# A change to a kernel

A Trainium2 kernel in raw Bass. Each change is traced through the code before it is run; then its result is given, and at the end why.

## The inputs

From the reference program:

~~~python
kernel_name = 'mk_xattn_ffn_d1_seqx_r8_e41e6f'
_drawn_inputs = setup_inputs
def setup_inputs(seed: int=0):
    np.random.seed(seed)
    _w = jnp.asarray
    def _rec_inputs():
        import jax
        import jax.numpy as jnp
        _rk = jax.random.key(seed)
        x = 7.22e-05 + 1 * jax.random.normal(jax.random.fold_in(_rk, 1), (32, 64, 256), jnp.float32)
        _lenS = 64 - jax.random.randint(jax.random.fold_in(_rk, 7), (32,), 0, max(1, 64 // 4) + 1, jnp.int32)
        _lenS2 = 64 - jax.random.randint(jax.random.fold_in(_rk, 8), (32,), 0, max(1, 64 // 4) + 1, jnp.int32)
        _ctx_2048P = jax.random.normal(jax.random.fold_in(_rk, 11), (32, 16, 256), jnp.float32)
        _ctx_2048c = jax.random.dirichlet(jax.random.fold_in(_rk, 511), 0.3 * jnp.ones((16,), jnp.float32), (32, 64))
        _ctx_2048t = jnp.einsum('bsk,bkd->bsd', _ctx_2048c, _ctx_2048P)
        _ctx_2048t = _ctx_2048t * jax.lax.rsqrt(jnp.mean(jnp.square(_ctx_2048t)) + 1e-12) * 0.953939
        ctx_2048 = 4.13588e-05 + 0.999923 * (_ctx_2048t + 0.3 * jax.random.normal(jax.random.fold_in(_rk, 611), (32, 64, 256), jnp.float32))
        return (x, ctx_2048)
    x, ctx_2048 = _rec_inputs()
    def _L0_xattn_setup():
        import jax, jax.numpy as jnp
        import numpy as np
        N_HEAD = 8
        key = jax.random.key(seed)
        k1, k2, k3 = jax.random.split(key, 3)
        b, d, m = (4, 128, 256)
        c, n = (128, 256)
        q = jax.random.normal(k1, (b, d, m), dtype=jnp.float32)
        k = jax.random.normal(k2, (d // d * b, d, n), dtype=jnp.float32).reshape(b, d, n)
        v = jax.random.normal(k3, (b, c, n), dtype=jnp.float32)
        return {'q': q, 'k': k, 'v': v}
    _L0_xattn_all = _L0_xattn_setup()
    _L0_xattn_in = {k: v for k, v in _L0_xattn_all.items() if k in ()}
    del _L0_xattn_all
    def _L0_ffn_setup():
        import jax, jax.numpy as jnp
        import numpy as np
        NUM_EXPERTS = 8
        TOP_K = 2
        EMB = 256
        MLP = 512
        B, S = (4, 128)
        key = jax.random.key(seed)
        ks = jax.random.split(key, 5)
        scale_x = 1.0
        return {'x': jax.random.normal(ks[0], (B, S, EMB), dtype=jnp.float32), 'gate_kernel': jax.random.normal(ks[1], (EMB, NUM_EXPERTS), dtype=jnp.float32) / np.sqrt(EMB), 'w0_kernel': jax.random.normal(ks[2], (NUM_EXPERTS, EMB, MLP), dtype=jnp.float32) / np.sqrt(EMB), 'w1_kernel': jax.random.normal(ks[3], (NUM_EXPERTS, EMB, MLP), dtype=jnp.float32) / np.sqrt(EMB), 'wo_kernel': jax.random.normal(ks[4], (NUM_EXPERTS, MLP, EMB), dtype=jnp.float32) / np.sqrt(MLP)}
    _L0_ffn_all = _L0_ffn_setup()
    _L0_ffn_in = {k: v for k, v in _L0_ffn_all.items() if k in ('gate_kernel', 'w0_kernel', 'w1_kernel', 'wo_kernel')}
    del _L0_ffn_all
    return {'x': x, 'ctx_2048': ctx_2048, 'L0_ffn_gate_kernel': _L0_ffn_in['gate_kernel'], 'L0_ffn_w0_kernel': _L0_ffn_in['w0_kernel'], 'L0_ffn_w1_kernel': _L0_ffn_in['w1_kernel'], 'L0_ffn_wo_kernel': _L0_ffn_in['wo_kernel']}
def setup_inputs(seed=0):
    import zlib
    import numpy as np
    out = dict(_drawn_inputs(seed))
    spreads = {}
    factors = {}
    for name, (base, spread) in spreads.items():
        noise = np.random.default_rng([zlib.crc32(name.encode()), seed]).standard_normal(out[name].shape)
        drawn = base * np.exp(spread * noise) if base else spread * noise
        out[name] = jnp.asarray(drawn.astype(out[name].dtype))
    for name, factor in factors.items():
        out[name] = (out[name] * factor).astype(out[name].dtype)
    return out
~~~

## The kernel

This version passes the check below. Parts that the changes do not touch are left out, as marked.

~~~python
import concourse.bass as bass
from concourse import mybir
from contextlib import ExitStack
def xattn_ffn_kernel(nc, x, ctx_in, gate_w, w0, w1, wo, out):
    f32 = mybir.dt.float32
    f16 = mybir.dt.float16
    bf16 = mybir.dt.bfloat16
    i32 = mybir.dt.int32
    u32 = mybir.dt.uint32
    ALU = mybir.AluOpType
    ACT = mybir.ActivationFunctionType
    AX = mybir.AxisListType
    P = 128
    B, S, M = x.shape
    HD = 8
    T = B * S // P
    ST = T // 2
    G = P // HD
    PAIRS = G // 2
    EPS = 1e-5
    SCALE = float(HD) ** -0.5
    QPARTS, KPARTS = 2, 3
    HR = QPARTS * KPARTS * HD
    MXP = 2
    ROWS = HR + MXP
    IMG = 64 + HR
    MXSCALE = 2.0 ** 14
    LEAD = 16
    TURN = 2
    STEPS = T * PAIRS
    PTN = 8
    EXPS = 3
    BW = 64
    SLOT_OF_Q = (1, 3, 2, 0)
    WINDOW = ((9, 36), (45, 63), (18, 45), (0, 9))
    E, _, F = w0.shape
    TOPK = 2
    KC, FC = M // P, F // P
    NT = B * S * TOPK // P + E - 1
    PAY = 3
    WSCALE = 2.0 ** 12
    W_LOADS = 3 * E
    UNITS = ST + 1
    unit_tiles = [(2 * m, 2 * m + 1) for m in range(ST - 2)] + [(T - 2,), (T - 4, T - 3), (T - 1,)]
    rows_at = {(2 * m + 5, 1): m for m in range(ST - 3)}
    logits_at = {(2 * m + 5, 3): m for m in range(ST - 3)}
    rows_at[T - 2, 5] = ST - 3
    logits_at[T - 2, 7] = ST - 3
    tile_order = [t for tiles in unit_tiles for t in tiles]
    top_before = [2 * sum(len(tiles) for tiles in unit_tiles[:n]) for n in range(UNITS)]
    slots = {}
    for g in range(ST):
        slots["v", g] = len(slots)
    for P_ in range(-LEAD, STEPS):
        t, p = P_ // PAIRS, P_ % PAIRS
        if P_ >= 0:
            slots["exp", P_, 0] = len(slots)
            slots["exp", P_, 1] = len(slots)
        if p == TURN and 0 <= t + 1 < T:
            slots["max", t + 1] = len(slots)
        if (t, p) in rows_at:
            slots["rows", rows_at[t, p]] = len(slots)
        if (t, p) in logits_at:
            slots["logits", logits_at[t, p]] = len(slots)
    for n in range(ST - 2, UNITS):
        slots["rows", n] = len(slots)
        slots["logits", n] = len(slots)
    ctx = ExitStack()
    with ctx:
        def sb(name, shape, dt=f32):
            return ctx.enter_context(nc.sbuf_tensor(name, shape, dt))
        def sem(name):
            return ctx.enter_context(nc.semaphore(name))
        def tile_of(a, t):
            rows = a.rearrange("b r m -> (b r) m")[P * t:P * t + P]
            return rows.rearrange("(p hd) m -> hd p m", p=PAIRS)
        x_rows = x.rearrange("(s u c) r m -> s (c r) u m", u=2, c=2)
        q_img = nc.dram_tensor("q_img", [3, IMG, PAIRS * 2 * M], f16).ap()
        k_img = nc.dram_tensor("k_img", [3, IMG, PAIRS * 2 * M], bf16).ap()
        acc = nc.dram_tensor("acc", [ST, P, 2, 2 * M], f32).ap()
        rden = nc.dram_tensor("rden", [ST, G, 2 * M], f32).ap()
        xacc = out.rearrange("b r m -> (b r) m")
        ROW0 = 1
        xrow = nc.dram_tensor("xrow", [ROW0 + B * S, M], f32).ap()
        xacc_rows = xacc.rearrange("(s u p) m -> s p u m", u=2, p=P)
        xrow_rows = xrow[ROW0:ROW0 + B * S].rearrange("(s u p) m -> s p u m", u=2, p=P)
        q_sb = sb("q_sb", [P, T, M])
# ... lines 88 to 90 left out
        c_sb = wo_sb[:, 0:T, :]
# ... lines 92 to 105 left out
        normed = sb("normed", [P, 2, M])
        qpart = sb("qpart", [P, QPARTS, 2, M], f16)
        kpart = sb("kpart", [P, KPARTS, 2, M], bf16)
        Q = [sb(f"Q{i}", [P, PAIRS, 2, M], f16) for i in range(3)]
        K = [sb(f"K{i}", [P, PAIRS, 2, M], bf16) for i in range(3)]
# ... lines 111 to 152 left out
        x_last, x2_last, inv_last, normed_last = (last[:, i] for i in range(4))
# ... lines 154 to 187 left out
        max_ps = [ctx.enter_context(nc.psum_tensor(f"max_ps{i}", [P, 2, 2, M], f32)) for i in range(2)]
        ring_ps = [ctx.enter_context(nc.psum_tensor(f"ring_ps{i}", [P, 2, M], f32)) for i in range(EXPS)]
        pv_ps = ctx.enter_context(nc.psum_tensor("pv_ps", [P, 2, M], f32))
        y_ps = [pv_ps, ring_ps[2]]
        x_in = [sem(f"x_in{i}") for i in range(ST)]
        c_in = [sem(f"c_in{i}") for i in range(ST)]
# ... lines 194 to 203 left out
        nbias_done = sem("nbias_done")
# ... lines 205 to 212 left out
        qk_in = [sem(f"qk_in{i}") for i in range(3)]
# ... lines 214 to 227 left out
        prod_done = sem("prod_done")
        x2_done = sem("x2_done")
        x2_out = sem("x2_out")
        unperm_fill = sem("unperm_fill")
        unperm_full = sem("unperm_full")
        xl_in = sem("xl_in")
        x2l_done = sem("x2l_done")
        x2l_out = sem("x2l_out")
        x2g_out = sem("x2g_out")
        veps3_done = sem("veps3_done")
        rstd3_done = sem("rstd3_done")
        ln3_done = sem("ln3_done")
        onehot_done = sem("onehot_done")
        pay_done = sem("pay_done")
        pool_told = sem("pool_told")
        w_in = sem("w_in")
        gate_in = sem("gate_in")
        pool_waited = sem("pool_waited")
        zero_out = sem("zero_out")
        ln2 = sem("ln2")
        ln2_done = sem("ln2_done")
        row_out = sem("row_out")
# ... lines 250 to 282 left out
        def bank(key):
            return ring_ps[slots[key] % EXPS]
        def vblock(t, nt, j, q):
            a, b = WINDOW[q]
            return vT[:, (2 * t + nt) * 4 + j, a:b]
        def cols(a, t, n=1):
            return a[:, bass.ds(t, n), :]
        def flat(a):
            return a.rearrange("p u m -> p (u m)")
        class Slots:
            def __init__(self, i, c):
                self.i, self.c, self.t, self.par = i, c, 2 * i + c, c % 2
                self.upto = i + c // 2 + 1
                self.peeled = isinstance(i, int)
            def at(self, d):
                return Slots(self.i, self.c + d)
            def has(self, d):
                return not self.peeled or 0 <= self.t + d < NT
        def first_of(s):
            return isinstance(s, int)
        def run_slots(engine, step):
            for c in range(3):
                step(Slots(0, c))
            with engine.Fori(0, (NT - 5) // 2) as i:
                for c in (3, 4):
                    step(Slots(i, c))
            for c in range(NT - 2, NT + 1):
                step(Slots(0, c))
        @block.sync
        def _(sp):
            def store_stack(g, k_too=True):
                if g >= 3:
                    sp.wait_ge(qk_in[g % 3], g // 3 * 64)
                for img, part, split in ((k_img, kpart, k_split), (q_img, qpart, q_split))[not k_too:]:
                    sp.wait_ge(split, g + 1)
                    for h in range(2):
                        half = slice(64 * h, 64 * h + 64)
                        for a in range(QPARTS):
                            r = 64 * h + HR // 2 * a
                            dst = img[g % 3, r:r + HR // 2].rearrange("(b d) (p n) -> (d p) b n", d=HD, p=PAIRS)
                            if img is k_img:
                                src = part[half].rearrange("r b u m -> r b (u m)")
                            else:
                                src = part[half, a:a + 1].rearrange("r o u m -> r o (u m)").broadcast_to([64, KPARTS, 2 * M])
                            sp.dma_start(dst, src).then_inc(stack_out, 16)
            def load_qk(g):
                if g >= 3:
                    sp.wait_ge(ring_full, slots["exp", PAIRS * (2 * (g - 3) + 2) - 1, 1] + 1)
                else:
                    sp.wait_ge(img_fill, 96)
                sp.wait_ge(stack_out, (g + 1) * 128)
                for i in range(2):
                    pairs = slice(PAIRS // 2 * i, PAIRS // 2 * (i + 1))
                    n = slice(PAIRS * M * i, PAIRS * M * (i + 1))
                    sp.dma_start(K[g % 3][0:IMG, pairs].rearrange("r p u m -> r (p u m)"), k_img[g % 3, :, n]).then_inc(qk_in[g % 3], 16)
                    sp.dma_start(Q[g % 3][0:IMG, pairs].rearrange("r p u m -> r (p u m)"), q_img[g % 3, :, n]).then_inc(qk_in[g % 3], 16)
            def load_max(t):
                sp.wait_ge(ring_read, slots["max", t] + 1)
                for h in range(2):
                    r = 64 * h + HR
                    sp.dma_start(Q[t // 2 % 3][r:r + MXP, :, t % 2, :],
                                 mrow[16 * h:16 * h + 16, t % 2, :]).then_inc(mrow_in[t % 2], 16)
            def store_rows(m):
                sp.wait_ge(ln2_done, m + 1)
                sp.dma_start(xrow_rows[m], normed[:, :, :]).then_inc(row_out, 16)
            def store_last_rows(n):
                i = n - (ST - 2)
                sp.wait_ge(ln3_done, i + 1)
                if i == 1:
                    sp.dma_start(xrow_rows[ST - 2], normed[:, :, :]).then_inc(row_out, 16)
                    sp.dma_start(xacc_rows[ST - 2], x2).then_inc(x2g_out, 16)
                else:
                    u = i // 2
                    sp.dma_start(xrow_rows[ST - 1][:, u, :], normed_last[:, u, :]).then_inc(row_out, 16)
                    sp.dma_start(xacc_rows[ST - 1][:, u, :], x2_last[:, u, :]).then_inc(x2l_out, 16)
            def store_acc(s):
                sp.wait_ge(pv_read, 2 * s + 2)
                sp.dma_start(acc[s].rearrange("r f n -> r (f n)"),
                             pvs.rearrange("p f u m -> p (f u m)")).then_inc(acc_out, 16)
            def load_den(s):
                sp.wait_ge(acc_out, (s + 1) * 16)
                if s > 0:
                    sp.wait_ge(rd_done, s)
                blocks = acc[s].rearrange("(j r) f n -> f r j n", j=4)
                for q in range(4):
                    r = (HD + 1) * q + HD if q < 3 else HD
                    sp.dma_start(den[32 * q:32 * q + 32, :], blocks[q // 3][r]).then_inc(den_in, 16)
            def load_num(s):
                if s > 0:
                    sp.wait_ge(x2_done, s)
                blocks = acc[s].rearrange("(j r) f n -> f j r n", j=4)
                for q in range(4):
                    r = (HD + 1) * q if q < 3 else 0
                    sp.dma_start(num[32 * q:32 * q + 32].rearrange("p u m -> p (u m)"),
                                 blocks[q // 3][:, r:r + HD]).then_inc(num_in, 16)
                sp.dma_start(xn[:, :, :], x_rows[s]).then_inc(num_in, 16)
            def store_rd(s):
                sp.wait_ge(rd_done, s + 1)
                sp.dma_start(rden[s].rearrange("g (c n) -> (g c) n", c=HD), rd[:, :]).then_inc(rd_out, 16)
            def load_rb(s):
                sp.wait_ge(rd_out, (s + 1) * 16)
                if s > 0:
                    sp.wait_ge(x2_done, s)
                sp.dma_start(rb.rearrange("p u m -> p (u m)"),
                             rden[s][:, None, :].broadcast_to([G, HD, 2 * M])).then_inc(num_in, 16)
            for t in range(6):
                sp.dma_start(q_sb[:, t, :], tile_of(x, t)).then_inc(x_in[t // 2], 16)
            store_stack(0, False)
            load_qk(0)
            sp.wait_ge(qk_in[0], 64)
            for t in range(6, T):
                sp.dma_start(q_sb[:, t, :], tile_of(x, t)).then_inc(x_in[t // 2], 16)
            store_stack(1)
            load_qk(1)
            sp.wait_ge(zero_fill, 1)
            sp.dma_start(xrow[ROW0 - 1:ROW0, :], zero[0:1, :]).then_inc(zero_out, 16)
            sp.dma_start(gate_sb[:, :, :], gate_w.rearrange("(k p) e -> p k e", p=P)).then_inc(gate_in, 16)
            load_max(0)
            store_stack(2)
            for t in range(T):
                s, par = t // 2, t % 2
                if par == 0:
                    if t >= 2:
                        store_acc(s - 1)
                    load_max(t + 1)
                    if t >= 2:
                        load_den(s - 1)
                        load_num(s - 1)
                    if s + 2 < ST:
                        load_qk(s + 2)
                    if t == T - 2:
                        sp.wait_ge(ring_full, slots["exp", PAIRS * (T - 4) - 1, 1] + 1)
                        sp.dma_start(x_last, x_rows[ST - 1]).then_inc(xl_in, 16)
                else:
                    if t >= 5:
                        store_rows(s - 2)
                    if t >= 3:
                        store_rd(s - 1)
                    if t + 1 < T:
                        load_max(t + 1)
                    if t >= 3:
                        load_rb(s - 1)
                    if s + 3 < ST:
                        store_stack(s + 3)
            for n in range(ST - 2, UNITS):
                store_last_rows(n)
            sp.wait_ge(x2_out, (ST - 2) * 16)
            sp.wait_ge(x2g_out, 16)
            sp.wait_ge(x2l_out, 32)
            sp.wait_ge(y_out, NT * 16)
        @block.gpsimd
        def _(g):
# ... lines 435 to 441 left out
            def split_k(s):
                k = c_sb[:, 2 * s:2 * s + 2, :]
                g.wait_ge(c_in[s], 32)
                if s > 0:
                    g.wait_ge(stack_out, s * 128)
# ... lines 447 to 453 left out
            def split_q(s):
                q = q_sb[:, 2 * s:2 * s + 2, :]
                g.wait_ge(qna_done, 2 * s)
                g.tensor_copy(qpart[:, 0], q).then_inc(q_chain, 1)
                g.wait_ge(q_chain, s + 1)
                g.tensor_tensor(qpart[:, 1], q, qpart[:, 0], ALU.subtract).then_inc(q_split, 1)
            def residual_sum(s):
                g.wait_ge(num_in, (s + 1) * 96)
                g.tensor_tensor(num[:, :, :], num[:, :, :], rb[:, :, :], ALU.mult).then_inc(prod_done, 1)
                g.wait_ge(prod_done, s + 1)
                if s > 0:
                    g.wait_ge(ln2_done, s)
                    g.wait_ge(x2_out, s * 16)
                g.tensor_tensor(x2, num[:, :, :], xn[:, :, :], ALU.add).then_inc(x2_done, 1)
                g.wait_ge(x2_done, s + 1)
                g.dma_start(xacc_rows[s], x2).then_inc(x2_out, 16)
            def residual_norm(s):
                g.wait_ge(veps2_done, s + 1)
                g.tensor_tensor(rstd2[:, :], veps2[:, :], mhalf[:, 0:2], ALU.pow).then_inc(rstd2_done, 1)
                g.wait_ge(rstd2_done, s + 1)
                if s > 0:
                    g.wait_ge(row_out, s * 16)
                    g.wait_ge(ring_full, slots["rows", s - 1] + 1)
                for u in range(2):
                    last = g.tensor_scalar(normed[:, u, :], x2[:, u, :], mv2[:, u, 0:1], rstd2[:, u:u + 1],
                                           ALU.subtract, ALU.mult)
                last.then_inc(ln2_done, 1)
            def rsqrt(a, b, n):
                g.wait_ge(veps_done, n)
                g.tensor_tensor(rstd[:, a:b], veps[:, a:b], mhalf[:, a:b], ALU.pow).then_inc(rstd_done, 1)
# ... lines 484 to 517 left out
            def load_w0(e):
                g.dma_start(w0_sb[:, KC * e:KC * e + KC, :], w0_view[:, KC * e:KC * e + KC, :]).then_inc(w_in, 16)
            def load_w1(e):
                g.wait_ge(pv_full, 8 * (2 * e + 2))
                g.dma_start(w1_sb[:, KC * e:KC * e + KC, :], w1_view[:, KC * e:KC * e + KC, :]).then_inc(w_in, 16)
            def load_wo(e):
                if e < E // 2:
                    g.wait_ge(k_split, ST)
                    for m in range(ST):
                        g.wait_ge(ring_read, slots["v", m] + 1)
                g.dma_start(wo_sb[:, FC * e:FC * e + FC, :], wo_view[:, FC * e:FC * e + FC, :]).then_inc(w_in, 16)
            for m in (3, 4):
# ... lines 530 to 554 left out
            def rsqrt_last(a, b, n):
                g.wait_ge(veps3_done, n)
                g.tensor_tensor(rstd3[:, a:b], veps3[:, a:b], mhalf[:, a:b], ALU.pow).then_inc(rstd3_done, 1)
# ... lines 558 to 574 left out
            def gather(sl):
                g.wait_ge(gidx_done, sl.t + 1)
                if sl.has(-2):
                    g.wait_ge(x_turned, sl.t - 1)
                g.sem_inc(pool_waited, 1)
                g.indirect_dma_start(gx[sl.par], None, xrow, bass.IndirectOffsetOnAxis(ap=gidx[sl.par][:, 0:1], axis=0)
                                     ).then_inc(gx_in[sl.par], 16)
            def scatter(sl):
                g.wait_ge(y_done, sl.t + 1)
                g.wait_ge(y_out, sl.t * 16)
                g.sem_inc(pool_waited, 1)
                g.indirect_dma_start(xacc, bass.IndirectOffsetOnAxis(ap=sidx[sl.par][:, 0:1], axis=0), y_sb[sl.par],
                                     None, compute_op=ALU.add).then_inc(y_out, 16)
            g.wait_ge(row_out, UNITS * 16)
            g.wait_ge(zero_out, 16)
            gather(Slots(0, 0))
            gather(Slots(0, 1))
            g.wait_ge(x2_out, (ST - 2) * 16)
            g.wait_ge(x2g_out, 16)
            g.wait_ge(x2l_out, 32)
            def experts(sl):
                if sl.has(2):
                    gather(sl.at(2))
                if sl.has(-1):
                    scatter(sl.at(-1))
            run_slots(g, experts)
        @block.scalar
        def _(a):
            def evac_v(g):
                ps = flat(bank(("v", g))).rearrange("p (b x) -> p b x", x=32)
                blocks = vT[:, 16 * g:16 * g + 16]
                first = blocks[:, :, 0:18].rearrange("p b (v w) -> p b v w", v=2)[:, :, :, 0:HD]
                second = blocks[:, :, 28:64].rearrange("p b (v w) -> p b v w", v=2)[:, :, :, HD:2 * HD]
                a.wait_ge(ring_full, slots["v", g] + 1)
                a.activation(first, ps[:, :, 0:16].rearrange("p b (v d) -> p b v d", d=HD), ACT.Copy)
                a.activation(second, ps[:, :, 16:32].rearrange("p b (v d) -> p b v d", d=HD),
                             ACT.Copy).then_inc(ring_read, 1)
            def evac_max(t):
                n = slots["max", t]
                a.wait_ge(ring_full, n + 1)
                if t >= 2:
                    a.wait_ge(mrow_in[t % 2], t // 2 * 32)
                a.activation(mrow[:, t % 2, :], bank(("max", t))[0:2 * MXP * PAIRS, 0, 0:M // 2].bitcast(f16),
                             ACT.Copy).then_inc(ring_read, 1)
            def evac_rows(m):
                w = len(unit_tiles[m]) * M
                a.wait_ge(ring_full, slots["rows", m] + 1)
                a.activation(gT.rearrange("p k t -> p (k t)")[:, 0:w], flat(bank(("rows", m)))[:, 0:w],
                             ACT.Copy).then_inc(ring_read, 1)
            def evac_logits(m):
                a.wait_ge(ring_full, slots["logits", m] + 1)
                if m > 0:
                    a.wait_ge(top_done, m)
                n = len(unit_tiles[m])
                a.activation(lgs[:, 0:n, :], bank(("logits", m))[:, 0:n, 0:E], ACT.Copy).then_inc(ring_read, 1)
            def exp(i, h):
                key = ("exp", i, h)
                if h == 0 and i % 2 == 0 and i >= 4:
                    a.wait_ge(pv_full, 2 * (i // 2 - 2) + 2)
                a.wait_ge(ring_full, slots[key] + 1)
                a.activation(pt[:, (2 * i + h) % PTN, :, :], bank(key)[:, :, :], ACT.Exp, scale=SCALE).then_inc(ring_read, 1)
            def evac_pv(t):
                a.wait_ge(pv_full, 8 * (t + 1))
                if t % 2 == 0 and t >= 2:
                    a.wait_ge(acc_out, t // 2 * 16)
                a.activation(pvs[:, :, t % 2, :], pv_ps[:, :, :], ACT.Copy).then_inc(pv_read, 1)
            def normalise(t):
                a.activation(q_sb[:, t, :], q_sb[:, t, :], ACT.Identity, bias=nbias[:, t:t + 1],
                             scale=rstd[:, t:t + 1]).then_inc(qna_done, 1)
            for t in range(6):
                a.dma_start(c_sb[:, t, :], tile_of(ctx_in, t)).then_inc(c_in[t // 2], 16)
            a.wait_ge(kc_fill, 1)
            for k in range(3):
                for img, fill in ((k_img, kc), (q_img, kc.bitcast(f16))):
                    a.dma_start(img[k, HR:64].rearrange("r (p n) -> (r p) n", p=PAIRS), fill[:, :]).then_inc(img_fill, 16)
            for k in range(3):
                a.dma_start(K[k][IMG:IMG + MXP].rearrange("r p u m -> r (p u m)"), kc[0:16, :]).then_inc(kc_in, 16)
            a.wait_ge(k_split, 1)
            for h in range(2):
                for i in range(QPARTS):
                    r = 64 * h + HR // 2 * i
                    a.dma_start(k_img[0, r:r + HR // 2].rearrange("(b d) (p n) -> (d p) b n", d=HD, p=PAIRS),
                                kpart[64 * h:64 * h + 64].rearrange("r b u m -> r b (u m)")).then_inc(stack_out, 16)
            a.wait_ge(nbias_done, 1)
            for t in range(2, 4):
                normalise(t)
            a.wait_ge(qk_in[0], 64)
            for t in range(6, T):
                a.dma_start(c_sb[:, t, :], tile_of(ctx_in, t)).then_inc(c_in[t // 2], 16)
            a.wait_ge(nbias_done, 2)
            for t in range(4, 6):
                normalise(t)
            a.wait_ge(v_fill, 4)
            for m in range(ST):
                evac_v(m)
            a.wait_ge(nbias_done, 3)
            for t in range(6, T):
                normalise(t)
            evac_max(0)
            for i in range(STEPS):
                t, p = i // PAIRS, i % PAIRS
                exp(i, 0)
                exp(i, 1)
                if p == 1 and t > 0:
                    evac_pv(t - 1)
                if p == TURN and t + 1 < T:
                    evac_max(t + 1)
                if (t, p) in rows_at:
                    evac_rows(rows_at[t, p])
                if (t, p) in logits_at:
                    evac_logits(logits_at[t, p])
            evac_pv(T - 1)
            for m in range(ST - 2, UNITS):
                evac_rows(m)
                evac_logits(m)
            a.wait_ge(gap_done, UNITS)
            a.activation(e2[:, :], gap[:, :], ACT.Exp).then_inc(e2_done, 1)
            def evac_x(sl):
                a.wait_ge(x_turned, sl.t + 1)
                if sl.has(-2):
                    a.wait_ge(h1_full, sl.t - 1)
                a.activation(xT[sl.par], ring_ps[1][:, 0, :], ACT.Copy).then_inc(xT_done, 1)
            def evac_inter(sl):
                a.wait_ge(inter_turned, sl.t + 1)
                if sl.has(-2):
                    a.wait_ge(y_full, sl.t - 1)
                a.activation(interT[sl.par], flat(ring_ps[0]), ACT.Copy).then_inc(interT_done, 1)
            evac_x(Slots(0, 0))
            def experts(sl):
                if sl.has(-1):
                    evac_inter(sl.at(-1))
                if sl.has(0):
                    a.wait_ge(h0_full, sl.t + 1)
                    if sl.has(-2):
                        a.wait_ge(inter_done, sl.t - 1)
                    a.activation(sil[sl.par], flat(max_ps[sl.par][:, 0]), ACT.Silu).then_inc(sil_done, 1)
                if sl.has(1):
                    evac_x(sl.at(1))
            run_slots(a, experts)
        @block.vector
        def _(v):
            ln_count = [0]
            def ln1_stats(a, b):
                for t in range(a, b):
                    if t % 2 == 0:
                        v.wait_ge(x_in[t // 2], 32)
                    v.bn_stats(stats[:, t, :], q_sb[:, t, :]).then_inc(ln, 1)
                ln_count[0] += b - a
                v.wait_ge(ln, ln_count[0])
                for t in range(a, b):
                    v.bn_aggr(mv[:, t, :], stats[:, t, :]).then_inc(ln, 1)
                ln_count[0] += b - a
                v.wait_ge(ln, ln_count[0])
                v.tensor_scalar(veps[:, a:b], mv[:, a:b, 1], EPS, None, ALU.add).then_inc(veps_done, 1)
            def ln1_bias(a, b, n):
                v.wait_ge(rstd_done, n)
                v.scalar_tensor_tensor(nbias[:, a:b], mv[:, a:b, 0], -1.0, rstd[:, a:b],
                                       op0=ALU.mult, op1=ALU.mult).then_inc(nbias_done, 1)
            v.memset(kc[:, :], MXSCALE).then_inc(kc_fill, 1)
            v.memset(zero[:, :], 0.0).then_inc(zero_fill, 1)
# ... lines 735 to 743 left out
            v.wait_ge(qn_done, 2)
            v.tensor_copy(qpart[:, 0], q_sb[:, 0:2, :]).then_inc(q_chain, 1)
            v.wait_ge(q_chain, 1)
            v.tensor_tensor(qpart[:, 1], q_sb[:, 0:2, :], qpart[:, 0], ALU.subtract).then_inc(q_split, 1)
            ln1_stats(2, 4)
            v.memset(pv_ps[:, :, :], 0.0).then_inc(pv_fill, 1)
# ... lines 750 to 752 left out
            def reduce(n):
                t, p = n // PAIRS, n % PAIRS
                v.wait_ge(max_full, n + 1)
                v.tensor_reduce(mx[:, t % 2, :, :, p].rearrange("q mt h -> q h mt"), max_ps[n % 2][:, :, :, :],
                                axis=AX.X, op=ALU.max).then_inc(max_read, 1)
            def parts(t):
                b = t % 2
                v.wait_ge(max_read, PAIRS * (t + 1))
                if t >= 2:
                    v.wait_ge(ring_full, slots["max", t - 2] + 1)
                v.tensor_scalar(mp[:, b, :, :, 0, :], mx[:, b, :, :, :], -1.0 / MXSCALE, None,
                                ALU.mult).then_inc(mp_chain, 1)
                v.wait_ge(mp_chain, t + 1)
                v.scalar_tensor_tensor(mp[:, b, :, :, 1, :], mx[:, b, :, :, :], -1.0 / MXSCALE, mp[:, b, :, :, 0, :],
                                       op0=ALU.mult, op1=ALU.subtract).then_inc(mp_done, 1)
            def rows_stats(m):
                v.wait_ge(x2_done, m + 1)
                for u in range(2):
                    v.bn_stats(stats2[:, u, :], x2[:, u, :]).then_inc(ln2, 1)
                v.wait_ge(ln2, m * 4 + 2)
                if m > 0:
                    v.wait_ge(ln2_done, m)
                for u in range(2):
                    v.bn_aggr(mv2[:, u, :], stats2[:, u, :]).then_inc(ln2, 1)
                v.wait_ge(ln2, m * 4 + 4)
                v.tensor_scalar(veps2[:, :], mv2[:, 0:2, 1], EPS, None, ALU.add).then_inc(veps2_done, 1)
            def choose(m):
                tiles = unit_tiles[m]
                n = len(tiles)
                v.wait_ge(ring_read, slots["logits", m] + 1)
                for u in range(n):
                    v.max(top[:, u, :], lgs[:, u, :]).then_inc(top_chain, 1)
                v.wait_ge(top_chain, top_before[m] + n)
                v.tensor_tensor(gap[:, tiles[0]:tiles[0] + n], top[:, 0:n, 1], top[:, 0:n, 0], ALU.subtract).then_inc(gap_done, 1)
                for u in range(n):
                    v.max_index(topi[:, u, :], top[:, u, :], lgs[:, u, :]).then_inc(top_chain, 1)
                v.wait_ge(top_chain, top_before[m] + 2 * n)
                v.tensor_copy(chosen[:, :, tiles[0]:tiles[0] + n],
                              topi[:, 0:n, 0:TOPK].rearrange("p u k -> p k u")).then_inc(top_done, 1)
            def recip(s):
                v.wait_ge(den_in, (s + 1) * 64)
                if s > 0:
                    v.wait_ge(rd_out, s * 16)
                v.reciprocal(rd[:, :], den[:, :]).then_inc(rd_done, 1)
            for i in range(-LEAD, STEPS - LEAD):
                t, p = i // PAIRS, i % PAIRS
                n = i + LEAD
                reduce(n)
                if n % PAIRS == PAIRS - 1:
                    parts(n // PAIRS)
                if n == 10:
                    ln1_stats(6, T)
                if n == 13:
                    ln1_bias(6, T, 4)
                if t >= 3 and t % 2 == 1 and p == 2:
                    recip((t - 3) // 2)
                if t >= 4 and t % 2 == 0 and p == 4:
                    rows_stats((t - 4) // 2)
                if t >= 5 and t % 2 == 1 and p == 6:
                    choose((t - 5) // 2)
            links = [0]
            def then(op):
                links[0] += 1
                op.then_inc(chain, 1)
                v.wait_ge(chain, links[0])
            def count(m, tiles):
                v.wait_ge(top_done, m + 1)
                a, n = tiles[0], len(tiles)
                then(v.tensor_tensor(A[:, :, a:a + n], chosen[:, :, a:a + n, None].broadcast_to([P, TOPK, n, E]),
                                     iota_e[:, None, None, :].broadcast_to([P, TOPK, n, E]), ALU.is_equal))
                then(v.tensor_tensor(cnt[:, a:a + n], A[:, 0, a:a + n], A[:, 1, a:a + n], ALU.add))
                for t in tiles:
                    at = tile_order.index(t)
                    if at + 1 < T:
                        then(v.tensor_tensor(before_t[:, tile_order[at + 1]], before_t[:, t], cnt[:, t], ALU.add))
                    else:
                        v.tensor_tensor(rowcount[:, :], before_t[:, t], cnt[:, t], ALU.add).then_inc(count_done, 1)
            def residual_last(u):
                v.wait_ge(unperm_full, 2 * u + 1)
                then(v.reciprocal(inv_last[:, u, :], max_ps[u][:, 1, 0, :]))
                v.wait_ge(unperm_full, 2 * u + 2)
                then(v.tensor_tensor(inv_last[:, u, :], max_ps[u][:, 0, 0, :], inv_last[:, u, :], ALU.mult))
                v.wait_ge(xl_in, 16)
                v.tensor_tensor(x2_last[:, u, :], inv_last[:, u, :], x_last[:, u, :], ALU.add).then_inc(x2l_done, 1)
                v.wait_ge(x2l_done, u + 1)
            def stats_last(x, a):
                n = len(x)
                for i in range(n):
                    then(v.bn_stats(stats3[:, a + i, :], x[i]))
                for i in range(n):
                    then(v.bn_aggr(mv3[:, a + i, :], stats3[:, a + i, :]))
                v.tensor_scalar(veps3[:, a:a + n], mv3[:, a:a + n, 1], EPS, None, ALU.add).then_inc(veps3_done, 1)
            def norm_last(out, x, a, n):
                v.wait_ge(rstd3_done, n)
                for i in range(len(x)):
                    last_op = v.tensor_scalar(out[i], x[i], mv3[:, a + i, 0:1], rstd3[:, a + i:a + i + 1],
                                              ALU.subtract, ALU.mult)
                last_op.then_inc(ln3_done, 1)
            rows_stats(ST - 3)
            v.wait_ge(tables, 7)
            v.wait_ge(k_split, ST)
            then(v.memset(before_t[:, 0], 0.0))
            for k in range(TOPK):
                then(v.tensor_copy(pay[:, 0, k, :], token1[:, :]))
            lead_e = E // 2
            for i in range(2):
                then(v.memset(ends[i][:, 0:lead_e], 0.0))
            recip(ST - 2)
            choose(ST - 3)
            count(ST - 3, range(T - 4))
            residual_last(0)
            stats_last([x2_last[:, 0, :]], 2)
            v.wait_ge(num_in, (ST - 1) * 96)
            then(v.tensor_tensor(num[:, :, :], num[:, :, :], rb[:, :, :], ALU.mult))
            v.wait_ge(x2_out, (ST - 2) * 16)
            v.tensor_tensor(x2, num[:, :, :], xn[:, :, :], ALU.add).then_inc(x2_done, 1)
            v.wait_ge(x2_done, ST - 1)
            x2_pair = [x2[:, u, :] for u in range(2)]
            stats_last(x2_pair, 0)
            norm_last([normed_last[:, 0, :]], [x2_last[:, 0, :]], 2, 1)
            v.wait_ge(row_out, (ST - 2) * 16)
            v.wait_ge(ring_full, slots["rows", ST - 3] + 1)
            norm_last([normed[:, u, :] for u in range(2)], x2_pair, 0, 2)
            residual_last(1)
# ... lines 877 to 911 left out
            def where(k):
                return v.tensor_tensor(onehot_t[:, k], slot_f[:, 1, k, :, None].broadcast_to([P, T, NT]),
                                       iota_t[:, None, :].broadcast_to([P, T, NT]), ALU.is_equal)
            def tell(c):
                then(v.tensor_tensor(told[:, c, 0], onehot_t[:, 0], pay[:, c, 0, :, None].broadcast_to([P, T, NT]), ALU.mult))
# ... lines 917 to 952 left out
            def next_gather(sl):
                if sl.has(-2):
                    v.wait_ge(gx_in[sl.par], (sl.upto - 1) * 16)
                v.tensor_scalar(gidx[sl.par][:, :], tok[:, bass.ds(sl.t, 1)], float(ROW0 - 1), None,
                                ALU.add).then_inc(gidx_done, 1)
# ... lines 958 to 987 left out
        def _(pe):
            def scores_max(n):
                t, p = n // PAIRS, n % PAIRS
                g, u = t // 2, t % 2
                if p == 0 and u == 0:
                    pe.wait_ge(qk_in[g % 3], (g // 3 + 1) * 64)
                if n >= 2:
                    pe.wait_ge(max_read, n - 1)
                for mt in range(2):
                    for h in range(2):
                        r = 64 * h
                        last = nc.tensor.matmul(max_ps[n % 2][:, h, mt, :],
                                                lhsT=Q[g % 3][r:r + HR, p, u, mt * P:(mt + 1) * P],
                                                rhs=K[g % 3][r:r + HR, p, u, :], start=True, stop=True)
                last.then_inc(max_full, 1)
            def free_ring(key):
                n = slots[key]
                if n >= EXPS:
                    pe.wait_ge(ring_read, n - EXPS + 1)
            def make_v(g):
                free_ring(("v", g))
                if g == 0:
                    pe.wait_ge(consts, 6)
                pe.wait_ge(c_in[g], 32)
                ps = flat(bank(("v", g)))
                for u in range(2):
                    for nt in range(2):
                        i = 2 * u + nt
                        last = nc.tensor.matmul(ps[:, i * P:(i + 1) * P], lhsT=c_sb[:, 2 * g + u, nt * P:(nt + 1) * P],
                                                rhs=perm[:, :], start=True, stop=True)
                last.then_inc(ring_full, 1)
            def turn_max(t):
                free_ring(("max", t))
                pe.wait_ge(mp_done, t + 1)
                for mt in range(2):
                    last = nc.tensor.transpose(bank(("max", t))[0:2 * MXP * PAIRS, 0, 64 * mt:64 * mt + 64].bitcast(f16),
                                               mp[:, t % 2, mt].rearrange("p h r j -> p (h r j)"), identh[:, :])
                last.then_inc(ring_full, 1)
# ... lines 1026 to 1039 left out
            def unpermute(u):
                if u == 0:
                    pe.wait_ge(unperm_fill, 8)
                    pe.wait_ge(max_read, STEPS)
                pe.wait_ge(pv_read, T - 1 + u)
                for which, to in ((1, 1), (0, 0)):
                    for f, a, b in ((0, 0, 96), (1, 96, P)):
                        last = nc.tensor.matmul(max_ps[u][a:b, to, 0, :], lhsT=unperm[:, which, a:b], rhs=pvs[:, f, u, :],
                                                start=True, stop=True)
                    last.then_inc(unperm_full, 1)
            def logits(m):
                free_ring(("logits", m))
                pe.wait_ge(ring_read, slots["rows", m] + 1)
                if m == 0:
                    pe.wait_ge(gate_in, 16)
                for u in range(len(unit_tiles[m])):
                    for k in range(KC):
                        last = nc.tensor.matmul(bank(("logits", m))[:, u, 0:E], lhsT=gT[:, 2 * u + k, :], rhs=gate_sb[:, k, :],
                                                start=(k == 0), stop=(k == KC - 1))
                last.then_inc(ring_full, 1)
# ... lines 1060 to 1070 left out
                        last = nc.tensor.matmul(bank(("exp", i, h))[:, nt, :],
                                                lhsT=K[g % 3][r:r + ROWS, p, u, nt * P:(nt + 1) * P],
                                                rhs=Q[g % 3][r:r + ROWS, p, u, :], start=True, stop=True)
                        if nt == 1:
                            last.then_inc(ring_full, 1)
            def pv(t, q, nt):
                if nt == 0:
                    pe.wait_ge(ring_read, slots["exp", PAIRS * t + 2 * q + 1, 1] + 1)
                    if q == 0 and t > 0:
                        pe.wait_ge(pv_read, t)
                for j in range(4):
                    lhsT = vblock(t, nt, j, q)
                    rows = WINDOW[q][1] - WINDOW[q][0]
                    last = nc.tensor.matmul(pv_ps[32 * j:32 * j + rows, q // 3, :], lhsT=lhsT,
                                            rhs=pt[:, (4 * q + j) % PTN, nt, :],
                                            start=(nt == 0 and q in (0, 3)), stop=(nt == 1 and q in (2, 3)))
                last.then_inc(pv_full, 1)
            for i in range(-LEAD, STEPS):
                t, p = i // PAIRS, i % PAIRS
                if i >= 0:
                    scores_exp(i)
                if p == TURN and 0 <= t + 1 < T:
                    turn_max(t + 1)
                if i + LEAD < STEPS:
                    scores_max(i + LEAD)
                if 0 <= i + LEAD - 2 < ST:
                    make_v(i + LEAD - 2)
                if i == 0:
                    pe.wait_ge(pv_fill, 1)
                    pe.wait_ge(v_fill, 4)
                if t >= 0 and p >= 2:
                    pv(t, (p - 2) // 2, p % 2)
                if p == 0 and t > 0:
                    pv(t - 1, 3, 0)
                    pv(t - 1, 3, 1)
                if (t, p) in rows_at:
# ... lines 1107 to 1114 left out
            for m in range(ST - 2, UNITS):
                turn_rows(m)
                logits(m)
            pe.wait_ge(ring_read, slots["logits", UNITS - 1] + 1)
            pe.wait_ge(count_done, 1)
            pe.wait_ge(tables, 7)
# ... lines 1121 to 1139 left out
            def turn_x(sl):
                pe.wait_ge(gx_in[sl.par], sl.upto * 16)
                if sl.has(-1):
                    pe.wait_ge(xT_done, sl.t)
                for k in range(KC):
                    last = nc.tensor.transpose(ring_ps[1][:, 0, k * P:(k + 1) * P], gx[sl.par][:, k * P:(k + 1) * P],
                                               ident[:, :])
                last.then_inc(x_turned, 1)
            def turn_inter(sl):
                pe.wait_ge(inter_done, sl.t + 1)
                if sl.has(-1):
                    pe.wait_ge(interT_done, sl.t)
                for k in range(FC):
                    last = nc.tensor.transpose(flat(ring_ps[0])[:, k * P:(k + 1) * P], inter[sl.par][:, k * P:(k + 1) * P],
                                               ident[:, :])
                last.then_inc(inter_turned, 1)
            def expert(sl):
                return pe.value_load(expert_of[0:1, bass.ds(sl.t, 1)])
            def weight(w, e, n, k):
                return w[:, bass.ds(e * n + k, 1), :].rearrange("p o m -> p (o m)")
            def hidden(sl, e):
                pe.wait_ge(xT_done, sl.t + 1)
                if sl.has(-2):
                    pe.wait_ge(inter_done, sl.t - 1)
                for w, bank_of, full in ((w0_sb, 0, h0_full), (w1_sb, 1, h1_full)):
                    for k in range(KC):
                        last = nc.tensor.matmul(flat(max_ps[sl.par][:, bank_of]), lhsT=xT[sl.par][:, k * P:(k + 1) * P],
                                                rhs=weight(w, e, KC, k), start=(k == 0), stop=(k == KC - 1))
                    last.then_inc(full, 1)
            def output(sl, e):
                pe.wait_ge(interT_done, sl.t + 1)
                if sl.has(-2):
                    pe.wait_ge(y_done, sl.t - 1)
                for k in range(FC):
                    last = nc.tensor.matmul(y_ps[sl.par][:, 0, :], lhsT=interT[sl.par][:, k * P:(k + 1) * P],
                                            rhs=weight(wo_sb, e, FC, k), start=(k == 0), stop=(k == FC - 1))
                last.then_inc(y_full, 1)
# ... lines 1177 to 1191 left out
def kernel(**inputs):
# ... lines 1193 to 1199 left out
    for name in names:
        a = _np.ascontiguousarray(inputs[name])
        arrays[f"in_{name}"] = a
        args.append(nc.dram_tensor(f"in_{name}", a.shape, _mybir.dt.from_np(a.dtype), kind="ExternalInput").ap())
    shape = inputs["x"].shape
    args.append(nc.dram_tensor("out", shape, _mybir.dt.float32, kind="ExternalOutput").ap())
# ... lines 1206 to 1209 left out
~~~

## The check

Each version is built for the chip and then run in the instruction-level simulator with its race detector on. The run must end, and the outputs must be finite and agree with the reference within bounds. A version can fail by a data race, a semaphore race, a deadlock, NaN or inf, wrong values, a read of memory that it has not written, or a refusal by the build. The simulator fills memory that was never written with NaN and refuses most reads of bytes that still belong to an earlier tile.

## Change 1, to the kernel above

~~~diff
--- before.py
+++ after.py
@@ -42,22 +42,26 @@
     W_LOADS = 3 * E
     UNITS = ST + 1
     unit_tiles = [(2 * m, 2 * m + 1) for m in range(ST - 2)] + [(T - 2,), (T - 4, T - 3), (T - 1,)]
-    rows_at = {(2 * m + 5, 1): m for m in range(ST - 3)}
-    logits_at = {(2 * m + 5, 3): m for m in range(ST - 3)}
-    rows_at[T - 2, 5] = ST - 3
-    logits_at[T - 2, 7] = ST - 3
+    rows_at = {(2 * m + 5, 6): m for m in range(ST - 3)}
+    logits_at = {(2 * m + 6, 0): m for m in range(ST - 3)}
+    rows_at[T - 1, 1] = ST - 3
+    logits_at[T - 1, 4] = ST - 3
+    V_EARLY = 3
+    v_at = {(2 * g - 4, 5): g for g in range(V_EARLY, ST)}
     tile_order = [t for tiles in unit_tiles for t in tiles]
     top_before = [2 * sum(len(tiles) for tiles in unit_tiles[:n]) for n in range(UNITS)]
     slots = {}
-    for g in range(ST):
+    for g in range(V_EARLY):
         slots["v", g] = len(slots)
-    for P_ in range(-LEAD, STEPS):
-        t, p = P_ // PAIRS, P_ % PAIRS
-        if P_ >= 0:
-            slots["exp", P_, 0] = len(slots)
-            slots["exp", P_, 1] = len(slots)
+    for i in range(-LEAD, STEPS):
+        t, p = i // PAIRS, i % PAIRS
+        if i >= 0:
+            slots["exp", i, 0] = len(slots)
+            slots["exp", i, 1] = len(slots)
         if p == TURN and 0 <= t + 1 < T:
             slots["max", t + 1] = len(slots)
+        if (t, p) in v_at:
+            slots["v", v_at[t, p]] = len(slots)
         if (t, p) in rows_at:
             slots["rows", rows_at[t, p]] = len(slots)
         if (t, p) in logits_at:
@@ -389,39 +393,39 @@
                 sp.dma_start(q_sb[:, t, :], tile_of(x, t)).then_inc(x_in[t // 2], 16)
             store_stack(0, False)
             load_qk(0)
-            sp.wait_ge(qk_in[0], 64)
-            for t in range(6, T):
-                sp.dma_start(q_sb[:, t, :], tile_of(x, t)).then_inc(x_in[t // 2], 16)
-            store_stack(1)
-            load_qk(1)
             sp.wait_ge(zero_fill, 1)
             sp.dma_start(xrow[ROW0 - 1:ROW0, :], zero[0:1, :]).then_inc(zero_out, 16)
             sp.dma_start(gate_sb[:, :, :], gate_w.rearrange("(k p) e -> p k e", p=P)).then_inc(gate_in, 16)
+            store_stack(1)
+            load_qk(1)
+            for t in range(6, 10):
+                sp.dma_start(q_sb[:, t, :], tile_of(x, t)).then_inc(x_in[t // 2], 16)
             load_max(0)
+            for t in range(10, T):
+                sp.dma_start(q_sb[:, t, :], tile_of(x, t)).then_inc(x_in[t // 2], 16)
             store_stack(2)
             for t in range(T):
                 s, par = t // 2, t % 2
                 if par == 0:
+                    load_max(t + 1)
                     if t >= 2:
                         store_acc(s - 1)
-                    load_max(t + 1)
+                    if s + 2 < ST:
+                        load_qk(s + 2)
                     if t >= 2:
                         load_den(s - 1)
                         load_num(s - 1)
-                    if s + 2 < ST:
-                        load_qk(s + 2)
                     if t == T - 2:
                         sp.wait_ge(ring_full, slots["exp", PAIRS * (T - 4) - 1, 1] + 1)
                         sp.dma_start(x_last, x_rows[ST - 1]).then_inc(xl_in, 16)
                 else:
-                    if t >= 5:
-                        store_rows(s - 2)
-                    if t >= 3:
-                        store_rd(s - 1)
                     if t + 1 < T:
                         load_max(t + 1)
                     if t >= 3:
+                        store_rd(s - 1)
                         load_rb(s - 1)
+                    if t >= 5:
+                        store_rows(s - 2)
                     if s + 3 < ST:
                         store_stack(s + 3)
             for n in range(ST - 2, UNITS):
@@ -658,18 +662,15 @@
             a.wait_ge(nbias_done, 1)
             for t in range(2, 4):
                 normalise(t)
-            a.wait_ge(qk_in[0], 64)
-            for t in range(6, T):
-                a.dma_start(c_sb[:, t, :], tile_of(ctx_in, t)).then_inc(c_in[t // 2], 16)
             a.wait_ge(nbias_done, 2)
             for t in range(4, 6):
                 normalise(t)
             a.wait_ge(v_fill, 4)
-            for m in range(ST):
+            for m in range(V_EARLY):
                 evac_v(m)
-            a.wait_ge(nbias_done, 3)
+            a.wait_ge(qk_in[0], 64)
             for t in range(6, T):
-                normalise(t)
+                a.dma_start(c_sb[:, t, :], tile_of(ctx_in, t)).then_inc(c_in[t // 2], 16)
             evac_max(0)
             for i in range(STEPS):
                 t, p = i // PAIRS, i % PAIRS
@@ -679,6 +680,11 @@
                     evac_pv(t - 1)
                 if p == TURN and t + 1 < T:
                     evac_max(t + 1)
+                if (t, p) in v_at:
+                    evac_v(v_at[t, p])
+                if 3 <= i < 3 + T - 6:
+                    a.wait_ge(nbias_done, 3)
+                    normalise(i + 3)
                 if (t, p) in rows_at:
                     evac_rows(rows_at[t, p])
                 if (t, p) in logits_at:
@@ -800,16 +806,16 @@
                 reduce(n)
                 if n % PAIRS == PAIRS - 1:
                     parts(n // PAIRS)
-                if n == 10:
+                if n == LEAD:
                     ln1_stats(6, T)
-                if n == 13:
+                if n == LEAD + 2:
                     ln1_bias(6, T, 4)
                 if t >= 3 and t % 2 == 1 and p == 2:
                     recip((t - 3) // 2)
                 if t >= 4 and t % 2 == 0 and p == 4:
                     rows_stats((t - 4) // 2)
-                if t >= 5 and t % 2 == 1 and p == 6:
-                    choose((t - 5) // 2)
+                if t >= 6 and t % 2 == 0 and p == 2:
+                    choose((t - 6) // 2)
             links = [0]
             def then(op):
                 links[0] += 1
@@ -857,11 +863,13 @@
             lead_e = E // 2
             for i in range(2):
                 then(v.memset(ends[i][:, 0:lead_e], 0.0))
+            choose(ST - 4)
+            count(ST - 4, range(T - 6))
             recip(ST - 2)
-            choose(ST - 3)
-            count(ST - 3, range(T - 4))
             residual_last(0)
             stats_last([x2_last[:, 0, :]], 2)
+            choose(ST - 3)
+            count(ST - 3, unit_tiles[ST - 3])
             v.wait_ge(num_in, (ST - 1) * 96)
             then(v.tensor_tensor(num[:, :, :], num[:, :, :], rb[:, :, :], ALU.mult))
             v.wait_ge(x2_out, (ST - 2) * 16)
@@ -1085,6 +1093,8 @@
                                             rhs=pt[:, (4 * q + j) % PTN, nt, :],
                                             start=(nt == 0 and q in (0, 3)), stop=(nt == 1 and q in (2, 3)))
                 last.then_inc(pv_full, 1)
+            for m in range(V_EARLY):
+                make_v(m)
             for i in range(-LEAD, STEPS):
                 t, p = i // PAIRS, i % PAIRS
                 if i >= 0:
@@ -1093,8 +1103,8 @@
                     turn_max(t + 1)
                 if i + LEAD < STEPS:
                     scores_max(i + LEAD)
-                if 0 <= i + LEAD - 2 < ST:
-                    make_v(i + LEAD - 2)
+                if (t, p) in v_at:
+                    make_v(v_at[t, p])
                 if i == 0:
                     pe.wait_ge(pv_fill, 1)
                     pe.wait_ge(v_fill, 4)
~~~

### Trace

1. The diff, hunk by hunk.
   - Slot table: `rows_at` and `logits_at` move later, `v_at` is new, and only v 0..2 precede the ring walk.
   - `sp` prologue: the `qk_in[0]` wait goes, and the zero and gate DMAs come earlier. The x tiles load as 6..9, then `load_max(0)`, then 10..15.
   - `sp` loop: `load_max` goes first, `load_qk` precedes `load_den`/`load_num`, and `store_rows` comes after `load_rb`.
   - `scalar`: V evacuation is split 3 + 5. The c tiles 6..15 load after the third, and normalise 6..15 moves to i=3..12.
   - `vector`: `ln1_stats(6,T)` moves to n=16 and `ln1_bias` to n=18. `choose` moves to even t, p=2. After the loop, choose/count run for 4, then 5.
   - `pe`: `make_v` 0..2 precede the loop, the rest follow `v_at`.

2. Constants: T=16, ST=8, PAIRS=8, STEPS=128, UNITS=9, E=8, NT=39. `v_at` is (2,5)→3, (4,5)→4, (6,5)→5, (8,5)→6, (10,5)→7. Rows 0..4 sit at (5,6),(7,6)..(13,6) and row 5 at (15,1). Logits 0..4 sit at (6,0)..(14,0) and logits 5 at (15,4).

3. Do the three orders agree on ring slots? The table gives v0,v1,v2 = 0,1,2, then max 0 = 3 (t=-1, p=2), exp(0,0)=4, exp(0,1)=5, exp(1,0)=6. PE issues `make_v` 0..2, `turn_max(0)`, then per i: `scores_exp`, `turn_max`, `make_v`, and rows/logits at the same place as before. Scalar reads exp, exp, max, v, rows, logits. At (2,5) both sides do exp, exp, v 3. At (15,1) both do exp, exp, rows 5, with `evac_pv(14)` outside the ring. The orders agree, and `free_ring` frees slot n only at `ring_read >= n-2`. Bank reuse is closed.

4. Is vT written before PV reads it? `pv(6,0,0)` waits `ring_read >= slots["exp",49,1]+1`. Slot v 3 is at i=21, so its evacuation increment is counted. Tile 14 needs v 7, evacuated at i=85 against i=112. Scalar waited `v_fill` 4 before v 0. Group g blocks `16*g` are not read by earlier tiles.

5. Can c_sb be overwritten by `load_wo` before `make_v(7)` reads it? `load_wo(e < 4)` waits `ring_read >= slots["v", m]+1` for every m, and the name resolves to the new slot. That closes the race. It may now hold gpsimd until (10,5), so a deadlock is tested. PE at i=85 needs `max_read` 100, meaning reduces 0..99. Vector can stall at (10,4) in `rows_stats(3)` only after reduce 100. The exp work needs `load_max(10)`, issued at sp t=9. So `make_v(7)` is reachable even if gpsimd stands before `residual_sum(3)`. The placement of the calls after `for m in (3, 4)` is left out; it follows the earlier residuals.

6. Startup: x tiles 10..15 now follow `load_max(0)`. Vector at n=16 waits `x_in[5..7]`. `load_max(0)` needs `evac_max(0)`, which needs `turn_max(0)` at i=-6, `parts(0)` at n=7 and v 0..2 evacuated. None needs vector beyond n=7. The matmuls for n=16 need `qk_in[1]`, issued earlier by sp. Scalar waits `nbias_done` 2 first, from ahead of the vector loop by the old order.

7. Normalise at i=3..12 waits `nbias_done` 3, given by vector at n=18 (i=2). `rstd_done` 4 comes from gpsimd. If that `rsqrt` stood before `split_k(1)`, n=16 would never come; the call lines are left out, so nothing is concluded. After split 1 it is safe: sp issues the x loads before `store_stack(2)`. `split_q(3)` needs `qna_done` 6, reached by `normalise(7)` at i=4; store_stack(3) is at sp t=1 and its first consumer is i=32.

8. The removed `qk_in[0]` wait in sp: q_sb tiles 6..15 have no earlier writer, and each pair has its own `x_in`. `store_stack(1)` still follows the `stack_out >= 128` wait in `load_qk(0)`, so that count cannot be met by later DMAs.

9. Does `load_qk` wipe max rows? It writes Q rows 0:112, including 48 and 49, which `load_max` also writes. At t=2, `load_max(3)` targets Q[1] and `load_qk(3)` targets Q[0]. Before `load_max(6)` at t=5, `turn_max(6)` needed reductions whose matmuls waited `qk_in[0] >= 128`. The rows are ordered.

10. The sp cycle test, middle trip t=8 (s=4). `load_max(9)` waits for the evacuation at (8,2). That needs `load_max(8)` from t=7 and `evac_pv(7)`, which waits on no `acc_out`. `load_qk(6)` waits exp 63, already past. `store_acc(3)` precedes the next even `evac_pv(8)` at (9,1). At t=9, `store_rd(3)` needs recip(3) at vector (9,2), fed by `load_den(3)` at t=8, and `load_rb(3)` needs `x2_done` 3. Neither needs `store_rows(2)`; that row store gates only `residual_norm(3)`. No cycle.

11. Rows and logits. `evac_rows(m)` overwrites gT after `ring_full` for rows m, and PE issues `turn_rows(m)` after `logits(m-1)`; the Trainium skill's TensorE page states that matmuls complete in program order. `evac_logits(m)` waits `top_done` m: choose(m-1) is at vector (2m+4,2), before (2m+6,0). normed is protected by the `slots["rows", s-1]` wait, and `residual_norm(s)` up to s=4 anyway follows veps2 at (2s+4,4), after (2s+3,6).

12. Vector tail. The loop ends at t=13, giving choose 0..3 (t=6,8,10,12). Then choose(4) and `count(4, range(10))` cover tiles 0..9 and leave `before_t[10]`. Choose(5) and count over (10,11) continue to `before_t[14]` by `tile_order`. `top_chain` values follow `top_before` in order, and `top_done` 5 then 6 match. choose(4) waits (14,0), needing nothing from recip(6). `residual_last(0)` waits `pv_read` 15, from i=121, and `x_last`. If unpermute comes before or after logits 5, PE needs only `rows_stats(5)`'s product, which precedes all this. `norm_last` into normed waits rows 5 at (15,1) and `row_out` 96, from `store_rows(5)` at t=15. sp reaches that through `store_rd(6)`, fed by recip(6), which vector has already passed.

13. Weighing: slot order, banks, Q rows, vT, gT, lgs and counts all close. The riskiest new access is the late read of c_sb by `make_v(7)` against the `wo_sb` load, closed by `g.wait_ge(ring_read, slots["v", m] + 1)`. What remains is the unprinted gpsimd order, as a possible deadlock. The forecast is a pass.

Verdict before the run: it passes the check (chance of passing: 82 in 100).

### Result

The version failed with a semaphore race.

~~~text
SemaphoreRace: SP (I-392) increments semaphore 174:row_out from 96 to 112 and is not ordered after DVE (I-2306)'s wait for it >= 96, which can be met by SP (I-390) (incremented it to 96) and also by this update: on hardware the wait may pass after either.
~~~

## Trying a fix

SP's I-392 raises `row_out` from 96 to 112; DVE's I-2306 waits for 96, which I-390 supplies. Six `store_rows` give 6*16 = 96, so I-390 is `store_rows(5)` at t=15 and I-392 is `store_last_rows(6)`. The latter waits only `ln3_done` 1, and that `norm_last` stands before DVE's `row_out` wait. Thus I-392 is ordered neither after the wait nor after the completion of I-390. The change moved `store_rows` behind `load_rb`. Before, DVE's `num_in` wait for 672 counted `load_rb(6)`, issued behind the row store, which likely carried the order. The repair can put the 112 increment after the 96. A wait in SP before the last stores does so and keeps the new order. Earlier `row_out` waits gate the next store through `ln2_done`.

~~~diff
--- before.py
+++ after.py
@@ -429,4 +429,5 @@
                     if s + 3 < ST:
                         store_stack(s + 3)
+            sp.wait_ge(row_out, (ST - 2) * 16)
             for n in range(ST - 2, UNITS):
                 store_last_rows(n)
~~~

SP now passes the completion of `store_rows(5)` before it issues any increment beyond 96, so the increment to 112 follows those that DVE's wait counted. The new wait can be met: all six row stores are already issued, and none needs a later SP instruction. No count or buffer changes. The remaining risk is a second fault hidden by this one, above all in the unprinted order of the Pool engine's calls or in the tail. Chance of passing: 82 in 100.

The patched version passed the check.

The run confirms that ordering the 112 increment behind the completed 96 removes the race; the patched version was not run on a chip. It is a cure, and the reordering of SP stays. Given up is the overlap of `store_last_rows(6)` with `store_rows(5)` in flight. Moving DVE's `row_out` wait above `norm_last([normed_last[:, 0, :]], ...)` would serve as well, untested. That `load_rb(6)` carried the old order remains likely, not shown.

## Why change 1 failed

The rule is that of the Trainium skill's DMA page: when two DMAs in flight share a semaphore, a wait for the earlier one's count can pass too soon, because early engine completions of the later one fill that count. An increment that the wait did not count is safe when it is ordered after the wait, or after the increments that the wait counted.

By that page a chip could be harmed too: DVE could overwrite `normed` while `store_rows(5)` still reads it (not run). In the order before the change, an engine's increment lands after its earlier writes, so `load_rb(6)` covers the store if both spray over 16 engines, which the patterns suggest.

The trace in hindsight. Step 12 went wrong: "`row_out` 96, from `store_rows(5)` at t=15". It named one source for the 96 and never listed the other increments of `row_out`. `store_last_rows` printed `.then_inc(row_out, 16)` behind `sp.wait_ge(ln3_done, i + 1)`, and the DVE tail printed the first `norm_last` above the `row_out` wait.

Step 10 looked at the moved `store_rows` only for a cycle ("that row store gates only `residual_norm(3)`"). That is too narrow for the last trip: `store_rows(5)` gates the DVE write of `normed`. The step did not ask what `load_rb(6)` had proved about a store issued ahead of it.

Step 8 made the right kind of check, that later DMAs cannot meet a count, but for `stack_out` alone. Step 11 found normed protected by the `slots["rows", s-1]` wait; that covers PE's read before `residual_norm(s)` writes, not the read by `store_rows(5)` before DVE's write in the tail. Step 13 went wrong in "counts all close" and in leaving only the unprinted gpsimd order open: the count of `row_out` did not close, and the printed lines of SP and DVE show it.

To carry over. When DMAs are reordered, list every increment of each moved DMA's semaphore. For each wait on an intermediate value, ask whether every increment that it does not count is ordered after the wait or after the increments that it counts; either is enough. Also ask which wait on a following DMA had covered the moved one.
